# A change to a kernel

A Trainium2 kernel in raw Bass. Each change is traced through the code before it is run; then its result is given, and at the end why.

## The inputs

From the reference program:

~~~python
kernel_name = 'mk_seq_postln_d2_jaxref_r8_c44c4c'
~~~

The reference program's inputs, by name, type and shape:

~~~text
L0_attn_x: float32 [4, 512, 128]
L0_attn_Wq: float32 [128, 512]
L0_attn_Wkv: float32 [128, 1024]
L0_attn_Wout: float32 [512, 128]
L0_attn_lambda_q1: float32 [32]
L0_attn_lambda_k1: float32 [32]
L0_attn_lambda_q2: float32 [32]
L0_attn_lambda_k2: float32 [32]
L0_attn_gamma: float32 [64]
L0_ffn_input_patterns: float32 [1024, 128]
L0_ffn_process_input_weights: float32 [512, 1024]
L0_ffn_process_values: float32 [512, 64]
L0_ffn_output_input_weights: float32 [1024, 64]
L0_ffn_output_patterns: float32 [1024, 128]
L1_attn_W_in: float32 [128, 384]
L1_attn_b_in: float32 [384]
L1_attn_W_out: float32 [128, 128]
L1_attn_b_out: float32 [128]
L1_attn_gamma: float32 [128]
L1_attn_beta: float32 [128]
L1_ffn_router_w: float32 [8, 128]
L1_ffn_w_fc: float32 [8, 512, 128]
L1_ffn_w_proj: float32 [8, 128, 512]
L1_ffn_shared_fc: float32 [512, 128]
L1_ffn_shared_proj: float32 [128, 512]
~~~

## The kernel

This version passes the check below. Parts that the changes do not touch are left out, as marked.

~~~python
from contextlib import ExitStack
import math
import numpy as np
import concourse.bass as bass
from concourse import mybir
F32 = mybir.dt.float32
F16 = mybir.dt.float16
ALU = mybir.AluOpType
ACT = mybir.ActivationFunctionType
AX = mybir.AxisListType
P = 128
D = 128
B = 4
S = 512
# ... lines 15 to 25 left out
N_IN, N_PROC, N_OUT, D_PV = 1024, 512, 1024, 64
# ... lines 27 to 33 left out
    def __init__(self, eng, sem, base=0):
        self.eng, self.sem, self.base, self.n = eng, sem, base, 0
# ... lines 36 to 39 left out
class Plan0:
    LEAD, TURN = 2, 4
    def __init__(self):
        self.G, self.N = 4 * B, 32 * B
        self.first = [("qk", 0), ("qk", 1), ("v", 0, 0), ("v", 0, 1)]
        self.order, self.extra = list(self.first), {}
# ... lines 46 to 74 left out
def attention0(nc, M):
    A, PS = Plan0(), M.PS
# ... lines 77 to 81 left out
    def sem(name):
        return ctx.enter_context(nc.semaphore(f"l0_{name}"))
    with ctx:
# ... lines 85 to 106 left out
        ms = sem("ms")
# ... lines 108 to 113 left out
        def part(g, low, k):
            return M.qk[:, g % 2, low, k, :]
# ... lines 116 to 119 left out
        def _(sp):
# ... lines 121 to 141 left out
        def _(pe):
            def slot(use):
                last = A.last_user(use)
                if last is not None:
                    if last[0] == "sc":
                        pe.wait_ge(exp_done, last[1] + 1)
                    elif last[0] == "qk":
                        pe.wait_ge(lo_done, last[1] + 1)
                    else:
                        pe.wait_ge(v_out, 2 * last[1] + last[2] + 1)
                return A.bank(use)
            def project(use):
                bank = slot(use)
                if use[0] == "qk":
                    g = use[1]
                    b, hp = g // 4, g % 4
                    pe.wait_ge(x_in[b], 16)
                    if g == 0:
                        pe.wait_ge(w_first, 16)
                    elif g == 1:
                        pe.wait_ge(w_in, 16 * (M.n_l0 + 1))
                    for k in range(2):
                        mm = pe.matmul(PS[:, bank + k, :], M.Wqk[:, hp, k, :], M.xT[:, b * S:(b + 1) * S], start=True, stop=True)
                else:
                    b, half = use[1:]
                    pe.wait_ge(x_in[b], 16)
                    for i in range(2):
                        t = b * S + (2 * half + i) * P
                        mm = pe.matmul(PS[:, bank + i, :], M.xT[:, t:t + P], M.Wv[:], start=True, stop=True)
                mm.then_inc(projected, 1)
# ... lines 172 to 187 left out
            def product(g, kt):
# ... lines 189 to 195 left out
                for j in range(2):
                    mm = pe.matmul(PS[64 * j:64 * j + 64, 7, :], M.V0[b % 2][:, kt, P * hp + DV0 * j:P * hp + DV0 * (j + 1)],
                                   M.turned[:, g % 2, j, kt, :], start=(kt == 0), stop=(kt == 3), skip_group_check=True)
                mm.then_inc(pv_done, 1)
            for use in A.first:
                project(use)
            for n in range(-A.LEAD, END + 8):
# ... lines 203 to 209 left out
                if n == N + A.TURN + 1:
# ... lines 211 to 216 left out
                    for i, b in enumerate((0, 1, 2)):
# ... lines 218 to 221 left out
                        for h in range(H0 // 2):
                            mm = pe.matmul(PS[32 * h:32 * h + 32, 4, :], M.blk[:, 32 * b:32 * b + 32], M.sqb[b][:, h, :],
                                           start=(b == 0), stop=(b == 2), skip_group_check=True)
                    mm.then_inc(ms, 1)
                if n in A.extra:
                    project(A.extra[n])
        @block.scalar
        def _(act):
            def high(use):
                g, bank = use[1], A.bank(use)
                act.wait_ge(projected, A.count[use])
                if g >= 2:
                    act.wait_ge(stack_in[(g - 2) % 4], 96 * ((g - 2) // 4 + 1))
                nc.scalar.activation(M.qk[:, g % 2, 0], PS[:, bank:bank + 2, :], ACT.Copy, scale=scale).then_inc(hi_done, 1)
# ... lines 236 to 254 left out
            for use in A.first:
                if use[0] == "qk":
                    high(use)
            act.wait_ge(own, 2)
            nc.scalar.activation(M.lams[:, 2:4], M.lams[:, 0:2], ACT.Exp).then_inc(lam_e, 1)
            for n in range(END + 9):
# ... lines 261 to 263 left out
                if use is not None and use[0] == "qk":
                    high(use)
# ... lines 266 to 268 left out
                if n == N + 1:
                    act.wait_ge(scored, N)
                    act.wait_ge(o_out, 8)
                    nc.scalar.activation(M.sqb[1], M.o[:, :, S:2 * S], ACT.Square).then_inc(sq_act, 1)
                if n == N + A.TURN:
# ... lines 274 to 276 left out
                    act.wait_ge(ms, 1)
# ... lines 278 to 284 left out
        def _(dve):
            def low(use):
                g, bank = use[1], A.bank(use)
                dve.wait_ge(hi_done, g + 1)
                if g >= 2:
                    dve.wait_ge(stack_in[(g - 2) % 4], 96 * ((g - 2) // 4 + 1))
                nc.vector.scalar_tensor_tensor(out=M.qk[:, g % 2, 1], in0=PS[:, bank:bank + 2, :], scalar=scale,
                                               in1=M.qk[:, g % 2, 0], op0=ALU.mult, op1=ALU.subtract).then_inc(lo_done, 1)
# ... lines 293 to 313 left out
            def join(n):
                dve.wait_ge(factor, n // 2 + 1)
                a, c = (M.Pr[:, (2 * n + i) % PRING, :] for i in range(2))
                nc.vector.scalar_tensor_tensor(out=a, in0=c, scalar=M.cc[:, n % 8:n % 8 + 1], in1=a,
                                               op0=ALU.mult, op1=ALU.add).then_inc(joined, 1)
            link = Links(dve, own)
            low(("qk", 0))
# ... lines 321 to 323 left out
            link(nc.vector.tensor_reduce(M.lams[:, 0:2], M.lamp[:], AX.X, ALU.add))
            low(("qk", 1))
# ... lines 326 to 331 left out
            link(nc.vector.tensor_scalar(M.nlam[:], M.lams[:, 4:5], -LAMBDA_INIT, None, ALU.add))
            for n in range(N + 1):
# ... lines 334 to 340 left out
                if use is not None:
                    if use[0] == "qk":
                        low(use)
# ... lines 344 to 351 left out
            for b in (0, 2):
                dve.wait_ge(o_out, 4 * b + 4)
                o = M.o[:, :, b * S:(b + 1) * S]
                nc.vector.tensor_tensor(M.sqb[b], o, o, ALU.mult).then_inc(prep, 1)
            dve.wait_ge(M.pre, 16 * M.n_pre)
            nc.vector.tensor_scalar(M.pat16[:, 0, :], M.patT, WSCALE, None, ALU.mult).then_inc(prep, 1)
            for h in range(H0 // 2):
                nc.vector.tensor_scalar(M.Wout[:, h, :], M.Wout[:, h, :], M.gam0[:, 0:1], 1.0 - LAMBDA_INIT, ALU.mult, ALU.mult)
            dve.wait_ge(prep, 4)
            nc.vector.scalar_tensor_tensor(out=M.pat16[:, 1, :], in0=M.patT, scalar=WSCALE, in1=M.pat16[:, 0, :],
                                           op0=ALU.mult, op1=ALU.subtract).then_inc(prep, 1)
            dve.wait_ge(roots, 2)
            nc.vector.tensor_tensor(M.inv[0], M.inv[0], M.s1T, ALU.add).then_inc(prep, 1)
# ... lines 365 to 395 left out
def attention1(nc, M):
    A, PS = Plan1(), M.PS
# ... lines 398 to 400 left out
    def sem(name):
        return ctx.enter_context(nc.semaphore(f"l1_{name}"))
    with ctx:
# ... lines 404 to 428 left out
        def _(sp):
# ... lines 430 to 454 left out
        def _(pool):
            def turn(nb, i, out, own, split):
# ... lines 457 to 462 left out
                nc.gpsimd.tensor_tensor(a, a, r, ALU.add).then_inc(own, 1)
# ... lines 464 to 473 left out
            def take_v(nb):
# ... lines 475 to 479 left out
                nc.gpsimd.tensor_tensor(
# ... lines 481 to 483 left out
                    ALU.add).then_inc(v_in, 1)
# ... lines 485 to 499 left out
            nc.gpsimd.tensor_tensor(M.x[:], M.x[:], M.x[:], ALU.add).then_inc(doubled, 1)
            pool.wait_ge(doubled, 2)
            nc.gpsimd.tensor_tensor(M.x[:], M.x[:], M.bo[:].rearrange("p (o d) -> p o d", o=1).broadcast_to([P, NT, D]),
                                    ALU.add)
            take_v(3)
        @block.tensor
        def _(pe):
# ... lines 507 to 524 left out
            def project(n):
                nb, i = A.early[n]
                bank, taken = A.early_bank(n)
                if taken:
                    pe.wait_ge(proj_out, taken)
                xb = M.xT[:, nb * S:(nb + 1) * S]
                if i < 4:
                    w_ = (M.WinR if i % 2 else M.Win)[:, (i // 2) * D:(i // 2 + 1) * D]
                    mm = pe.matmul(PS[:, bank, :], w_, xb, start=True, stop=True)
                else:
                    for c in range(4):
                        mm = pe.matmul(PS[:, bank, c * D:(c + 1) * D], xb[:, c * P:(c + 1) * P], M.Win[:, 2 * D:3 * D],
                                       start=True, stop=True)
                mm.then_inc(projected, 1)
# ... lines 539 to 546 left out
            def product(k):
# ... lines 548 to 555 left out
                for j in range(J):
                    h = w * J + j
                    mm = pe.matmul(PS[32 * j:32 * j + 32, 7, :], M.V1[b % 2][:, kt, 32 * h:32 * h + 32],
                                   M.Pr[:, (J * k + j) % RING, :], start=(kt == 0), stop=(kt == 3), skip_group_check=True)
                mm.then_inc(pv_done, 1)
            def warm(n, bank):
                for _ in range(n):
                    pe.matmul(PS[:, bank, :], M.wh[:, 0, 0:P], M.wl[:, 0, :], start=True, stop=True)
            for n in range(3):
                project(n)
# ... lines 566 to 568 left out
            for n in range(10):
# ... lines 570 to 573 left out
                project(n + 3)
            for j in range(J):
# ... lines 576 to 579 left out
                if j < 3:
                    project(13 + j)
# ... lines 582 to 604 left out
        def _(act):
            def exp(k, j):
                n = J * k + j
                act.wait_ge(st_ready, n + 1)
                if j == 0 and k >= 4:
                    act.wait_ge(pv_done, k - 3)
                nc.scalar.activation(M.Pr[:, n % RING, :], PS[:, 4 + n % 3, :], ACT.Exp, scale=A.scale).then_inc(exp_done, 1)
            def take_output(g):
                act.wait_ge(pv_done, 4 * (g + 1))
                b, w = g // W, g % W
                if b and w == 0:
                    act.wait_ge(k_split, B - 1)
                    if b >= 2:
                        act.wait_ge(v_in, b + 1)
                nc.scalar.activation(M.o[:, w, b * S:(b + 1) * S], PS[:, 7, :], ACT.Copy).then_inc(o_evac, 1)
            def take_projection(n):
                nb, i = A.early[n]
                act.wait_ge(projected, n + 1)
                if (nb, i) == (1, 4):
                    act.wait_ge(v_in, 1)
                src = PS[:, A.early_bank(n)[0], :]
                if i < 4:
                    col = (0, 2, 1, 3)[i]
                    nc.scalar.activation(raw(nb, i), src, ACT.Identity, bias=M.bqk[:, col:col + 1]).then_inc(proj_out, 1)
                else:
                    nc.scalar.activation(raw(nb, i), src, ACT.Copy).then_inc(proj_out, 1)
            for n in range(13):
                take_projection(n)
            for j in range(J):
                exp(0, j)
                if j < 3:
                    take_projection(13 + j)
            for k in range(K):
                for j in range(J):
                    if k + 1 < K:
                        exp(k + 1, j)
                    if k % 4 == 0 and k and j == 0:
                        take_output(k // 4 - 1)
            take_output(G - 1)
        @block.vector
        def _(dve):
            def reduce(use):
                g, qt, pair = use[1:]
                bank = A.bank(use)
                dve.wait_ge(ready, A.place[use] + 1)
                cols = M.negm[:, g % 2, 8 * pair:8 * pair + 8].rearrange("p (j q) -> p j q", q=4)[:, :, qt]
                nc.vector.tensor_reduce(cols, PS[:, bank:bank + 2, :], AX.X, ALU.max, negate=True).then_inc(freed, 1)
            def take_row(use):
                g = use[1]
                dve.wait_ge(ready, A.place[use] + 1)
                if g >= 2:
                    dve.wait_ge(max_in[g % 2], 16 * (g // 2))
                nc.vector.tensor_copy(M.mrow[g % 2][0:4 * J, :], PS[0:4 * J, A.bank(use), 0:P]).then_inc(freed, 1)
            for use in A.order[:A.step[0]]:
                if use[0] == "sm":
                    reduce(use)
                else:
                    take_row(use)
            for k in range(K):
                for use in A.slots(k):
                    if use[0] == "sm":
                        reduce(use)
                    elif use[0] == "turn":
                        take_row(use)
def spread(ap, n):
    p, a = ap.shape
    return ap.rearrange("p (a o) -> p a o", o=1).broadcast_to([p, a, n])
def l0_output(nc, M):
    PS = M.PS
    HP = H0 // 2
    NTI = N_IN // P
    I32 = mybir.dt.int32
    ctx = ExitStack()
    def sem(name):
        return ctx.enter_context(nc.semaphore(f"out0_{name}"))
    with ctx:
        own = sem("own")
        sq = sem("sq")
        ms = sem("ms")
        rms = sem("rms")
        inv = sem("inv")
# ... lines 686 to 691 stand in the diff
        yT = sem("yT")
        yT_c = sem("yT_c")
        y = sem("y")
        x1 = sem("x1")
        x1T = sem("x1T")
        x_hi = sem("x_hi")
        x_lo = sem("x_lo")
        acts = sem("acts")
        gelu = sem("gelu")
        block = ctx.enter_context(nc.Block())
        @block.sync
        def _(sp):
            M.load_ffn(sp)
        @block.vector
        def _(dve):
            link = Links(dve, own)
            def cut_rest(i):
                dve.wait_ge(cut_hi, i + 1)
                nc.vector.scalar_tensor_tensor(out=M.rest[i], in0=M.cut[i][:, 0, :], scalar=M.blk[:, 128:129], in1=M.inv[i],
                                               op0=ALU.mult, op1=ALU.add).then_inc(rest, 1)
            def stack_parts(i):
                dve.wait_ge(rest, i + 1)
                dve.wait_ge(cut_mid, i + 1)
                nc.vector.scalar_tensor_tensor(out=M.invs[i], in0=M.cut[i][:, 1, :], scalar=M.blk[:, 129:130], in1=M.rest[i],
                                               op0=ALU.mult, op1=ALU.add).then_inc(stacked, 1)
            def invert_last():
                dve.wait_ge(rms, 1)
                link(nc.vector.tensor_tensor(M.inv[1], M.inv[1], M.s1T, ALU.add))
                nc.vector.reciprocal(M.inv[1], M.inv[1]).then_inc(inv, 1)
                dve.wait_ge(inv, 1)
            def norm(b):
                for h in range(HP):
# ... lines 724 to 739 stand in the diff
                for i in range(3):
                    link(nc.vector.scalar_tensor_tensor(out=u, in0=r, scalar=-0.5, in1=v, op0=ALU.mult, op1=ALU.mult))
                    link(nc.vector.tensor_tensor(u, u, r, ALU.mult))
                    link(nc.vector.scalar_tensor_tensor(out=r, in0=u, scalar=1.5, in1=r, op0=ALU.add, op1=ALU.mult))
                for t in range(TPB):
                    i = TPB * b + t
                    ins = nc.vector.tensor_scalar(M.x[:, i, :], M.x[:, i, :], M.mv[:, t, 0:1], M.rstd[:, t:t + 1],
                                                  ALU.subtract, ALU.mult)
                ins.then_inc(x1, 1)
            def low(b):
                dve.wait_ge(x_hi, b + 1)
                nc.vector.tensor_tensor(M.x16[:, 1, b * S:(b + 1) * S], PS[:, 7, :], M.x16[:, 0, b * S:(b + 1) * S],
                                        ALU.subtract).then_inc(x_lo, 1)
            cut_rest(0)
# ... lines 754 to 770 stand in the diff
                if i:
                    act.wait_ge(inv, 1)
                nc.scalar.activation(M.cut[i][:, 0, :], M.inv[i], ACT.Copy).then_inc(cut_hi, 1)
            def middle(i):
                act.wait_ge(rest, i + 1)
                nc.scalar.activation(M.cut[i][:, 1, :], M.rest[i], ACT.Copy).then_inc(cut_mid, 1)
            high(0)
            middle(0)
            nc.scalar.activation(M.sqb[B - 1], M.o[:, :, (B - 1) * S:B * S], ACT.Square).then_inc(sq, 1)
            act.wait_ge(ms, 1)
            nc.scalar.activation(M.inv[1], PS[:, 4, :], ACT.Sqrt).then_inc(rms, 1)
            def take_yT(b):
# ... lines 783 to 804 stand in the diff
                for h in range(first, last):
# ... lines 806 to 865 stand in the diff
    NTI, NTP, NTO = N_IN // P, N_PROC // P, N_OUT // P
    NC = 2 * NX
    LV, CD = 8, 15
    ctx = ExitStack()
    def sem(name):
        return ctx.enter_context(nc.semaphore(f"ffn_{name}"))
    with ctx:
        own = sem("own")
        zeroed = sem("zeroed")
        compared = sem("compared")
        counted = sem("counted")
        equal = sem("equal")
        greater = sem("greater")
        ranked = sem("ranked")
        rep = sem("rep")
        made = sem("made")
        taken = sem("taken")
        PART, LIN, REPT, AGG, LIN3, RES = range(1, 7)
        PART_C, REPT_C, AGG_C, RES_C = range(1, 5)
        lin_g = sem("lin_g")
        rx = sem("rx")
        turning = sem("turning")
        turned = sem("turned")
        high_done = sem("high_done")
        split = sem("split")
        pmax = sem("pmax")
        pexp = sem("pexp")
        prow = sem("prow")
        act3 = sem("act3")
        spreadb = sem("spread")
        var = sem("var")
        std = sem("std")
        std_z = sem("std_z")
        xn = sem("xn")
        xnT = sem("xnT")
        xnT_c = sem("xnT_c")
        w_in = [sem(f"w_in{i}") for i in range(M.NSTAGE)]
        w_hi = sem("w_hi")
        w_lo = sem("w_lo")
        l1_in = sem("l1_in")
        block = ctx.enter_context(nc.Block())
        @block.sync
        def _(sp):
            for c in range(NC):
                if c == M.NSTAGE:
                    M.load_l1(sp, l1_in)
                if c >= M.NSTAGE:
                    sp.wait_ge(w_lo, c - M.NSTAGE + 1)
                M.load_chunk(sp, c).then_inc(w_in[c % M.NSTAGE], 16)
            sp.wait_ge(l1_in, 16 * M.n_l1)
            for n, (dst, parts) in enumerate(M.sides):
                sp.wait_ge(split, n + 1)
                for r, i in enumerate(parts):
                    sp.dma_start(dst[0][r::4, 0, :], M.qk[0::4, 0, i, 0, :]).then_inc(M.set_in[0], 16)
        @block.gpsimd
        def _(pool):
            nc.gpsimd.memset(M.colb[:], 0.0).then_inc(zeroed, 1)
            nc.gpsimd.memset(M.eps2[:], EPS_LN * EPS_LN).then_inc(zeroed, 1)
            pool.wait_ge(made, LIN3)
            nc.gpsimd.memset(M.V[:], 0.0).then_inc(zeroed, 1)
            pool.wait_ge(zeroed, 3)
            nc.gpsimd.memset(M.V[:].rearrange("p k (h e) -> p k h e", e=32)[:, :, :, DH1], 1.0)
        @block.tensor
        def _(pe):
            def count(base):
                for l in range(LV):
                    pe.wait_ge(compared, base + l + 1)
                    for n in range(NTI):
                        mm = pe.matmul(PS[:, 4, 0:B * CD], M.ones16, M.cmp[:, n].rearrange("p b c -> p (b c)"),
                                       start=(n == 0), stop=(n == NTI - 1))
                    mm.then_inc(counted, 1)
            def rank(i):
                pe.wait_ge(equal, i)
                out = PS[:, 5, 0:NTI * B].rearrange("p (n b) -> p n b", b=B)
                pe.matmul(out, M.tri16, M.eq16[:], start=True, stop=False, skip_group_check=True)
                for n in range(NTI - 1):
                    pe.matmul(out[:, n + 1:NTI], M.ones16, M.eq16[:, n:n + 1].broadcast_to([P, NTI - 1 - n, B]),
                              start=False, stop=False, skip_group_check=True)
                pe.wait_ge(greater, i)
                pe.matmul(out, M.ones16, M.gts[:].rearrange("p (o b) -> p o b", o=1).broadcast_to([P, NTI, B]),
                          start=False, stop=True, skip_group_check=True).then_inc(ranked, 1)
# ... lines 947 to 949 left out
            for n in range(NTI):
                j = n % 4
                mm = pe.matmul(PS[32 * j:32 * j + 32, 0, :], M.colb[:, n, :], M.piwT[:, n, :], start=(n < 4), stop=(n >= 4),
                               skip_group_check=True)
# ... lines 954 to 972 left out
            for n in range(NTO):
                j = n % 4
                mm = pe.matmul(PS[32 * j:32 * j + 32, 3, 0:D], M.colb[:, n, :], M.opat[:, n, :], start=(n < 4), stop=(n >= 4),
                               skip_group_check=True)
# ... lines 977 to 981 left out
            def turn_x(b):
                pe.wait_ge(xn, b + 1)
                if b >= 2:
                    pe.wait_ge(xnT_c, b - 1)
                for t in range(TPB):
                    mm = pe.transpose(PS[:, 4 + b % 2, t * P:(t + 1) * P], M.xn[b][:, t, :], M.ident[:])
                mm.then_inc(xnT, 1)
            turn_x(0)
# ... lines 990 to 995 left out
            turn_x(1)
            turn_x(2)
            pe.wait_ge(var, B)
            pe.wait_ge(w_lo, NC)
            for _ in range(10):
                pe.matmul(PS[:, 2, :], M.wh[:, 0, 0:P], M.wl[:, 0, :], start=True, stop=True)
            turn_x(3)
        @block.scalar
        def _(act):
            def high(first, last):
                for c in range(first, last):
                    act.wait_ge(w_in[c % M.NSTAGE], 16 * (c // M.NSTAGE + 1))
                    nc.scalar.activation(M.wh[:, c, :], M.wst[:, c % M.NSTAGE, :], ACT.Copy, scale=WSCALE).then_inc(w_hi, 1)
            high(0, 8)
# ... lines 1010 to 1013 left out
            high(8, 10)
# ... lines 1015 to 1017 left out
            high(10, 14)
# ... lines 1019 to 1024 left out
            high(14, NC)
# ... lines 1026 to 1039 left out
            def norm(b):
                act.wait_ge(rx, b + 1)
                for t in range(TPB):
                    i = TPB * b + t
                    ins = nc.scalar.activation(M.xn[b][:, t, :], M.x[:, i, :], ACT.Identity, scale=M.rx[:, i:i + 1],
                                               bias=M.nbx[:, i:i + 1])
                ins.then_inc(xn, 1)
# ... lines 1047 to 1050 left out
            norm(0)
            root(1)
            take(0)
            norm(1)
            root(2)
            norm(2)
# ... lines 1057 to 1059 left out
            norm(3)
# ... lines 1061 to 1065 left out
        def _(dve):
            link = Links(dve, own)
            def low(c):
                if c < NC:
                    dve.wait_ge(w_hi, c + 1)
                    nc.vector.scalar_tensor_tensor(out=M.wl[:, c, :], in0=M.wst[:, c % M.NSTAGE, :], scalar=WSCALE,
                                                   in1=M.wh[:, c, :], op0=ALU.mult, op1=ALU.subtract).then_inc(w_lo, 1)
            def over(ap, n):
                return ap.rearrange("p (b o) -> p b o", o=1).broadcast_to([P, B, n])
            def select(x, k, i, scale, lows, wait):
                base = LV * (i - 1)
                xb = x.rearrange("p n (b o) -> p n b o", o=1).broadcast_to([P, NTI, B, CD])
                first = M.digits[:, 0, :].bitcast(F32)
                def compare(cand, l):
                    nc.vector.tensor_tensor(M.cmp[:], xb, cand, ALU.is_ge).then_inc(compared, 1)
                    if l >= wait:
                        low(lows + l - wait)
                    dve.wait_ge(counted, base + l + 1)
                def reached(weight, out):
                    link(nc.vector.tensor_scalar(M.hit[:], PS[:, 4, 0:B * CD], float(k), weight, ALU.is_ge, ALU.mult))
                    with nc.allow_low_precision(reason="a digit in place is a whole number of at most 15 times a power of two"):
                        link(nc.vector.tensor_reduce(out, M.hit[:].rearrange("p (b c) -> p b c", c=CD), AX.X, ALU.add))
                compare(first.rearrange("p (a b c) -> p a b c", a=1, b=1).broadcast_to([P, NTI, B, CD]), 0)
# ... lines 1089 to 1097 left out
                for l in range(1, LV):
                    cand = M.cand[:].bitcast(F32).rearrange("p (n b) c -> p n b c", n=1).broadcast_to([P, NTI, B, CD])
# ... lines 1100 to 1102 left out
                    if l >= wait:
                        low(lows + l - wait)
# ... lines 1105 to 1109 left out
                bound = M.word[:].bitcast(F32).rearrange("p (n b) -> p n b", n=1).broadcast_to([P, NTI, B])
                nc.vector.tensor_tensor(M.eq16[:], x, bound, ALU.is_equal).then_inc(equal, 1)
                link(nc.vector.tensor_tensor(M.gt16[:], x, bound, ALU.is_gt))
                with nc.allow_low_precision(reason="counts of at most 8"):
                    nc.vector.tensor_reduce(M.gts[:], M.gt16[:].rearrange("p n b -> p b n"), AX.X, ALU.add).then_inc(greater, 1)
                dve.wait_ge(ranked, i)
                dve.wait_ge(equal, i)
                link(nc.vector.scalar_tensor_tensor(out=M.pick[:], in0=PS[:, 5, 0:NTI * B].rearrange("p (n b) -> p n b", b=B),
                                                    scalar=float(k), in1=M.eq16[:], op0=ALU.is_lt, op1=ALU.mult))
                link(nc.vector.tensor_tensor(M.pick[:], M.pick[:], M.gt16[:], ALU.add))
# ... lines 1120 to 1124 left out
            for c in range(5, 9):
                low(c)
# ... lines 1127 to 1136 left out
            link(nc.vector.tensor_reduce(M.tops[:, 9:10], M.rowb[:], AX.X, ALU.add))
            link(nc.vector.reciprocal(M.tops[:, 10:11], M.tops[:, 9:10]))
            nc.vector.tensor_scalar(M.rowb[:], M.rowb[:], M.tops[:, 10:11], None, ALU.mult).then_inc(prow, 1)
            for c in range(9, 13):
                low(c)
            dve.wait_ge(act3, 1)
            select(M.act3[:], K_OUT, 2, 1.0, 13, 0)
            def add(b):
# ... lines 1145 to 1147 left out
                link(nc.vector.tensor_tensor(x, x, row, ALU.add))
# ... lines 1149 to 1161 left out
            def rotate(i, n, bank, out):
                dve.wait_ge(turning, 2 * i + n + 1)
                return nc.vector.scalar_tensor_tensor(out=out[n], in0=PS[:, bank, :], scalar=M.bqk[:, i + 2 * n:i + 2 * n + 1],
                                                      in1=(M.cos, M.sin)[n][:], op0=ALU.add, op1=ALU.mult)
            def join(i, ins, out):
                link(ins)
                nc.vector.tensor_tensor(out[0], out[0], out[1], ALU.add).then_inc(turned, 1)
# ... lines 1169 to 1172 left out
            add(0)
            factors(0)
            add(1)
            factors(1)
            add(2)
# ... lines 1178 to 1180 left out
            add(3)
# ... lines 1182 to 1189 left out
class Plan2:
# ... lines 1191 to 1195 left out
    def tile(u, first):
        i, r = divmod(u - first, TPB)
# ... lines 1198 to 1207 left out
def experts(nc, M):
    A, PS = Plan2(), M.PS
# ... lines 1210 to 1212 left out
    def sem(name):
        return ctx.enter_context(nc.semaphore(f"moe_{name}"))
    with ctx:
# ... lines 1216 to 1243 left out
        def _(pe):
            def turn_o(t):
                last = t - 2 if t < TPB else t - 1
                if last >= 0:
                    pe.wait_ge(cx, last + 1)
# ... lines 1249 to 1251 left out
            def turn_cx(t):
                pe.wait_ge(cx, t + 1)
                last = t - 2 if t < TPB else t - 1
                if last >= 0:
                    pe.wait_ge(cxT_c, last + 1)
# ... lines 1257 to 1259 left out
            def project_cx(t):
                pe.wait_ge(cxT_c, t + 1)
                last = t - 2 if t < TPB else t - 1
                if last >= 0:
                    pe.wait_ge(y_added, last + 1)
# ... lines 1265 to 1278 left out
            def hidden(n):
# ... lines 1280 to 1286 left out
                xh, xl = M.xTh[:, b * S:(b + 1) * S], M.xTl[:, b * S:(b + 1) * S]
                out = PS[:, n % A.HB, :]
                pe.matmul(out, M.fch[:, cols], xh, start=True, stop=False)
                pe.matmul(out, M.fch[:, cols], xl, start=False, stop=False)
                pe.matmul(out, M.fcl[:, cols], xh, start=False, stop=True).then_inc(h_ready, 1)
            def project(n):
                u, f, e = n % U, n % NF, n // NF
                if f == 0 and e >= A.OB:
                    pe.wait_ge(o_free, e - A.OB + 1)
                pe.wait_ge(lo_done, n + 1)
                hh, hl = M.hh[n % A.Q], M.hl[n % A.Q]
                w = u * D
                for t in range(TPB):
                    out = PS[:, 3 + e % A.OB, t * D:(t + 1) * D]
                    cols = slice(t * P, (t + 1) * P)
                    pe.matmul(out, hh[:, cols], M.prh[:, w:w + D], start=(f == 0 and t == 0), stop=False,
                              skip_group_check=True)
                    pe.matmul(out, hh[:, cols], M.prl[:, w:w + D], start=False, stop=False, skip_group_check=True)
                    mm = pe.matmul(out, hl[:, cols], M.prh[:, w:w + D], start=False, stop=(f == NF - 1 and t == TPB - 1),
                                   skip_group_check=True)
                mm.then_inc(p_done, 1)
# ... lines 1308 to 1319 left out
            for n in range(N):
                if n + A.LEAD < N:
                    hidden(n + A.LEAD)
                project(n)
# ... lines 1324 to 1336 left out
        def _(act):
# ... lines 1338 to 1355 left out
            for n in range(N):
# ... lines 1357 to 1363 left out
                nc.scalar.activation(M.sq[n % A.SB], M.r[n % A.RB], ACT.Square).then_inc(sq_done, 1)
# ... lines 1365 to 1377 left out
        def _(pool):
            for n in range(N):
# ... lines 1380 to 1382 left out
                nc.gpsimd.tensor_copy(M.hh[n % A.Q], M.sq[n % A.SB]).then_inc(hi_done, 1)
        @block.vector
        def _(dve):
# ... lines 1386 to 1394 left out
            def add(t):
                dve.wait_ge(y, t + 1)
                nc.vector.tensor_tensor(M.x[:, t, :], M.x[:, t, :], PS[:, A.y_bank(t), 0:D], ALU.add).then_inc(y_added, 1)
            class Norm:
# ... lines 1399 to 1406 left out
                def step(self):
# ... lines 1408 to 1410 left out
                    link(nc.vector.scalar_tensor_tensor(out=self.r, in0=self.u, scalar=1.5, in1=self.r,
                                                        op0=ALU.add, op1=ALU.mult))
                def guess(self):
# ... lines 1414 to 1416 left out
                    link(nc.vector.tensor_scalar(self.v, self.mv[:, :, 1], EPS_LN, None, ALU.add))
                    link(nc.vector.tensor_scalar(self.r.bitcast(I32), self.v.bitcast(I32), -0.5, 1597463007.0,
                                                 ALU.mult, ALU.add))
# ... lines 1420 to 1432 left out
            def weigh(b, part):
# ... lines 1434 to 1443 left out
                elif part == 1:
                    dve.wait_ge(lexp, b + 1)
                    link(nc.vector.tensor_reduce(one, prob, AX.X, ALU.add))
# ... lines 1447 to 1452 left out
                elif part == 3:
                    link(nc.vector.tensor_tensor(M.gt[:], M.gt[:], M.eq[:], ALU.add))
                    link(nc.vector.tensor_reduce(kept, M.gt[:], AX.X, ALU.add))
                    link(nc.vector.scalar_tensor_tensor(out=kept, in0=kept, scalar=1.5, in1=prob, op0=ALU.is_lt, op1=ALU.mult))
                else:
                    link(nc.vector.tensor_reduce(one, kept, AX.X, ALU.add))
# ... lines 1459 to 1462 left out
            def combine(e):
# ... lines 1464 to 1466 left out
                for t in range(TPB):
                    prev = M.acc[b % 2][:, t, :] if i else M.x[:, TPB * b + t, :]
                    ins = nc.vector.scalar_tensor_tensor(out=M.acc[b % 2][:, t, :], in0=PS[:, 3 + e % A.OB, t * D:(t + 1) * D],
                                                         scalar=M.comb[:, TPB * b + t, i:i + 1], in1=prev,
                                                         op0=ALU.mult, op1=ALU.add)
# ... lines 1472 to 1477 left out
            def finish(b):
                if b >= 2:
                    dve.wait_ge(y_out[b % 2], 16 * (b // 2))
                after.scale(lambda t: M.y[b % 2][:, t, :], acc_of(b), y_ready)
            link(nc.vector.memset(M.comb[:], 1.0 / WSCALE))
            divide(0)
            for t in range(TPB):
                if t + 1 < TPB:
                    divide(t + 1)
                add(t)
# ... lines 1488 to 1495 left out
            for n in range(N):
# ... lines 1497 to 1500 left out
                nc.vector.tensor_tensor(M.hl[n % A.Q], M.sq[n % A.SB], M.hh[n % A.Q], ALU.subtract).then_inc(lo_done, 1)
# ... lines 1502 to 1506 left out
                if b:
# ... lines 1508 to 1514 left out
                    elif u == 15:
                        finish(b - 1)
                if n >= NF + 1 and u % NF == 1:
                    combine(n // NF - 1)
                if b + 1 < B:
                    if A.tile(u, 2) is not None:
                        divide(TPB * (b + 1) + A.tile(u, 2))
                    if A.tile(u, 8) is not None:
                        add(TPB * (b + 1) + A.tile(u, 8))
# ... lines 1524 to 1544 left out
            finish(B - 1)
        @block.sync
        def _(sp):
# ... lines 1548 to 1554 left out
def build(nc, I, out, debug=None):
    M = Memory()
    M.out_dram = out
    with ExitStack() as ctx:
# ... lines 1559 to 1562 left out
        M.PS = ctx.enter_context(nc.psum_tensor("PS", [P, 8, BANK], F32))
        M.xT_dram = I["xT"]
        M.x = sb("x_tokens", [P, NT, D])
        M.xT = sb("x_transposed", [P, T])
        M.ident = sb("ident", [P, P])
        M.eps = sb("eps", [P, 1])
        M.stats = sb("stats", [P, NT, 6])
        M.mv = sb("mv", [P, NT, 2])
        M.std = sb("std", [P, NT])
        M.rstd = sb("rstd", [P, NT])
        M.Qs = sb("q_stack", [P, NQK, S], F16)
        M.Ks = sb("k_stack", [P, NQK, S], F16)
        M.Pr = sb("exp_ring", [P, PRING, S])
        M.qk = sb("qk_parts", [P, 2, 4, 2, S], F16)
        M.V = sb("V", [P, 4, 512])
        M.Vn = sb("V_next", [P, 4, 512])
        M.negm = sb("neg_max", [P, 2, 16])
        M.mrow = [sb(f"max_row{i}", [16, P], F16) for i in range(2)]
        M.actsum = sb("actsum", [P, N_IN // P, B])
        M.ffn_in = ctx.enter_context(nc.semaphore("ffn_in"))
        M.pre = ctx.enter_context(nc.semaphore("out0_in"))
        M.set_in = [ctx.enter_context(nc.semaphore(f"l1_set_in{i}")) for i in range(2)]
        M.stack_in = [ctx.enter_context(nc.semaphore(f"l1_stack_in{i}")) for i in range(B)]
        M.piwT = M.qk[:].rearrange("p h a b c -> p (h a b c)").bitcast(F32).rearrange("p (n c) -> p n c", c=N_PROC)
        with ExitStack() as l0:
# ... lines 1588 to 1605 left out
            M.pat16 = sb0("pat_halves", [P, 2, N_IN], F16)
            M.blk, M.spread = sb0("blk", [P, 4 * 32 + 2]), sb0("spread", [P, B, H0 // 2, P], mybir.dt.bfloat16)
            M.Wout = M.Wv[:].rearrange("p (h n) -> p h n", n=D)
            stacks = [a[:].rearrange("p a b -> p (a b)").bitcast(F32) for a in (M.Qs, M.Ks)]
            M.sqb = [stacks[b // 2][:, 2048 * (b % 2):2048 * (b % 2 + 1)].rearrange("p (h q) -> p h q", h=4) for b in range(B)]
            vn, vv = (v[:].rearrange("p a b -> p (a b)") for v in (M.V, M.Vn))
            M.patT, M.oiwT = vn[:, 0:N_IN], vn[:, N_IN:2 * N_IN]
            def load_output(sp):
                pairs = [(M.x[:], I["x"].rearrange("(t p) d -> p t d", p=P)), (M.gam0[:], I["gamma0"]),
                         (M.Wout, I["Wout"].rearrange("(h p) n -> p h n", p=P)), (M.patT, I["patT"]), (M.blk[:], I["blk"]),
# ... lines 1616 to 1626 left out
            M.yT = [spare[:, 512 * i:512 * i + 512] for i in range(2)]
            M.x16 = spare[:, 4096:4096 + T].bitcast(F16).rearrange("p (k t) -> p k t", k=2)
# ... lines 1629 to 1642 left out
        if debug == "x1":
            return M
        with ExitStack() as l1:
# ... lines 1646 to 1703 left out
            with ExitStack() as l1a:
# ... lines 1705 to 1718 left out
                with ExitStack() as po:
# ... lines 1720 to 1730 left out
                    M.sq = [ring[:, (3 + i) * S:(4 + i) * S] for i in range(Plan2.SB)]
# ... lines 1732 to 1740 left out
def kernel(**inputs):
# ... lines 1742 to 1764 left out
    blk = np.zeros((P, 4 * 32 + 2), np.float32)
    by_set = blk[:, 0:128].reshape(2, DV0, B, 4, 2 * B)
# ... lines 1767 to 1770 left out
    blk[:, 128] = np.where(row_set == 0, 0.0, -1.0)
    blk[:, 129] = np.where(row_set == 2, -1.0, 0.0)
# ... lines 1773 to 1789 left out
    arrays = {
        "x": laid(x), "xT": laid(x.T),
        "Wqk": laid(np.stack([by_chunk(row("L0_attn_Wq")), by_chunk(Wkv[:, :512])], axis=2)), "Wv": laid(Wkv[:, 512:]),
        "spread": spread_rows,
         "Wout": row("L0_attn_Wout"),
# ... lines 1795 to 1808 left out
        "ident": np.eye(P, dtype=np.float32), "eps": np.full((P, 1), EPS_LN, np.float32), "blk": blk, "sel": sel, "digits": digits, "counters": counters,
# ... lines 1810 to 1822 left out
~~~

## The check

Each version is built for the chip and then run in the instruction-level simulator with its race detector on. The run must end, and the outputs must be finite and agree with the reference within bounds. A version can fail by a data race, a semaphore race, a deadlock, NaN or inf, wrong values, a read of memory that it has not written, or a refusal by the build. The simulator fills memory that was never written with NaN and refuses most reads of bytes that still belong to an earlier tile.

## Change 1, to the kernel above

~~~diff
--- before.py
+++ after.py
@@ -686,6 +686,7 @@
         cut_hi = sem("cut_hi")
         cut_mid = sem("cut_mid")
         rest = sem("rest")
+        y_taken = sem("y_taken")
         stacked = sem("stacked")
         spr = sem("spr")
         normed = sem("normed")
@@ -724,16 +725,18 @@
                     o = M.o[:, h, b * S:(b + 1) * S]
                     dve.wait_ge(spr, HP * b + h + 1)
                     nc.vector.tensor_tensor(o, o, PS[:, 2 + h % 2, :], ALU.mult).then_inc(normed, 1)
-            def finish(b):
+            def begin(b):
                 x = M.x[:, TPB * b:TPB * (b + 1), :]
                 dve.wait_ge(y, b + 1)
-                link(nc.vector.tensor_tensor(x, x, PS[:, 5, :].rearrange("p (t d) -> p t d", d=D), ALU.add))
+                nc.vector.tensor_tensor(x, x, PS[:, 5, :].rearrange("p (t d) -> p t d", d=D), ALU.add).then_inc(y_taken, 1)
+                dve.wait_ge(y_taken, b + 1)
                 for t in range(TPB):
                     ins = nc.vector.bn_stats(M.stats[:, t, :], M.x[:, TPB * b + t, :])
                 link(ins)
                 for t in range(TPB):
                     ins = nc.vector.bn_aggr(M.mv[:, t, :], M.stats[:, t, :])
                 link(ins)
+            def finish(b):
                 v, r, u = M.std[:, 0:TPB], M.rstd[:, 0:TPB], M.std[:, TPB:2 * TPB]
                 link(nc.vector.tensor_scalar(v, M.mv[:, 0:TPB, 1], EPS_LN, None, ALU.add))
                 link(nc.vector.tensor_scalar(r.bitcast(I32), v.bitcast(I32), -0.5, 1597463007.0, ALU.mult, ALU.add))
@@ -754,17 +757,23 @@
             stack_parts(0)
             norm(0)
             norm(1)
-            for b in range(B):
-                finish(b)
-                if 1 <= b and b + 1 < B:
-                    norm(b + 1)
-                if b == 1:
-                    cut_rest(1)
-                low(b)
-                if b == 0:
-                    invert_last()
-                if b == 1:
-                    stack_parts(1)
+            begin(0)
+            finish(0)
+            begin(1)
+            low(0)
+            finish(1)
+            norm(2)
+            low(1)
+            invert_last()
+            cut_rest(1)
+            begin(2)
+            finish(2)
+            stack_parts(1)
+            norm(3)
+            low(2)
+            begin(3)
+            finish(3)
+            low(3)
         @block.scalar
         def _(act):
             def high(i):
@@ -783,22 +792,25 @@
                 act.wait_ge(yT, b + 1)
                 nc.scalar.activation(M.yT[b % 2], PS[:, 6, :], ACT.Copy).then_inc(yT_c, 1)
             take_yT(0)
+            take_yT(1)
             for b in range(B):
-                if b + 1 < B:
-                    take_yT(b + 1)
                 act.wait_ge(x1T, b + 1)
                 nc.scalar.activation(M.x16[:, 0, b * S:(b + 1) * S], PS[:, 7, :], ACT.Copy).then_inc(x_hi, 1)
-                if b == 1:
-                    middle(1)
                 for n in range(NTI):
+                    if b == 1 and n == 3:
+                        take_yT(2)
+                    if b == 1 and n == 5:
+                        high(1)
+                    if b == 1 and n == 7:
+                        middle(1)
+                    if b == 2 and n == 5:
+                        take_yT(3)
                     i = b * NTI + n
                     act.wait_ge(acts, i + 1)
                     if i >= 2:
                         act.wait_ge(gelu, i - 1)
                     nc.scalar.activation(M.junk[i % 2], PS[:, i % 2, :], ACT.Gelu, scale=1.0 / WSCALE,
                                          accum_out=M.actsum[:, n, b:b + 1]).then_inc(gelu, 1)
-                if b == 0:
-                    high(1)
         @block.tensor
         def _(pe):
             def spread_factors(b, first=0, last=HP):
@@ -806,60 +818,87 @@
                     if HP * b + h >= 2:
                         pe.wait_ge(normed, HP * b + h - 1)
                     pe.matmul(PS[:, 2 + h % 2, :], M.spread[:, b, h, :], M.invs[b // 3], start=True, stop=True).then_inc(spr, 1)
-            def project(b):
-                if b >= 1:
+            def project(b, h):
+                if h == 0 and b >= 1:
                     pe.wait_ge(yT_c, b)
-                for h in range(HP):
-                    pe.wait_ge(normed, HP * b + h + 1)
-                    mm = pe.matmul(PS[:, 6, :], M.Wout[:, h, :], M.o[:, h, b * S:(b + 1) * S],
-                                   start=(h == 0), stop=(h == HP - 1))
-                mm.then_inc(yT, 1)
+                pe.wait_ge(normed, HP * b + h + 1)
+                mm = pe.matmul(PS[:, 6, :], M.Wout[:, h, :], M.o[:, h, b * S:(b + 1) * S],
+                               start=(h == 0), stop=(h == HP - 1))
+                if h == HP - 1:
+                    mm.then_inc(yT, 1)
             def turn_y(b):
                 pe.wait_ge(yT_c, b + 1)
                 if b >= 1:
-                    pe.wait_ge(x1, b)
+                    pe.wait_ge(y_taken, b)
                 for t in range(TPB):
                     mm = pe.transpose(PS[:, 5, t * P:(t + 1) * P], M.yT[b % 2][:, t * P:(t + 1) * P], M.ident[:])
                 mm.then_inc(y, 1)
-            pe.wait_ge(stacked, 1)
-            spread_factors(0)
-            pe.wait_ge(sq, 1)
-            for h in range(HP):
-                mm = pe.matmul(PS[32 * h:32 * h + 32, 4, :], M.blk[:, 32 * (B - 1):32 * B], M.sqb[B - 1][:, h, :],
-                               start=True, stop=True, skip_group_check=True)
-            mm.then_inc(ms, 1)
-            project(0)
-            spread_factors(1, 0, 2)
-            turn_y(0)
-            for b in range(B):
-                if b + 1 < B:
-                    spread_factors(b + 1, 2)
-                    project(b + 1)
+            def turn_x(b):
                 pe.wait_ge(x1, b + 1)
                 if b >= 1:
                     pe.wait_ge(x_lo, b)
                 for t in range(TPB):
                     mm = pe.transpose(PS[:, 7, t * P:(t + 1) * P], M.x[:, TPB * b + t, :], M.ident[:])
                 mm.then_inc(x1T, 1)
-                if b + 1 < B:
-                    turn_y(b + 1)
-                xh, xl = (M.x16[:, i, b * S:(b + 1) * S] for i in range(2))
-                for n in range(NTI):
-                    i = b * NTI + n
-                    if n == NTI - 2 and b + 2 < B:
-                        if b + 2 == B - 1:
-                            pe.wait_ge(stacked, 2)
-                        spread_factors(b + 2, 0, 2)
-                    if i >= 2:
-                        pe.wait_ge(gelu, i - 1)
-                    ph, pl = (M.pat16[:, k, n * P:(n + 1) * P] for k in range(2))
-                    if n == 0:
-                        pe.wait_ge(x_hi, b + 1)
-                    pe.matmul(PS[:, i % 2, :], ph, xh, start=True, stop=False)
-                    pe.matmul(PS[:, i % 2, :], pl, xh, start=False, stop=False)
-                    if n == 0:
-                        pe.wait_ge(x_lo, b + 1)
-                    pe.matmul(PS[:, i % 2, :], ph, xl, start=False, stop=True).then_inc(acts, 1)
+            def pattern(b, n):
+                i = b * NTI + n
+                xh, xl = (M.x16[:, k, b * S:(b + 1) * S] for k in range(2))
+                ph, pl = (M.pat16[:, k, n * P:(n + 1) * P] for k in range(2))
+                if i >= 2:
+                    pe.wait_ge(gelu, i - 1)
+                if n == 0:
+                    pe.wait_ge(x_hi, b + 1)
+                pe.matmul(PS[:, i % 2, :], ph, xh, start=True, stop=False)
+                pe.matmul(PS[:, i % 2, :], pl, xh, start=False, stop=False)
+                if n == 0:
+                    pe.wait_ge(x_lo, b + 1)
+                pe.matmul(PS[:, i % 2, :], ph, xl, start=False, stop=True).then_inc(acts, 1)
+            for _ in range(14):
+                pe.matmul(PS[:, 7, :], M.pat16[:, 0, 0:P], M.pat16[:, 1, 0:S], start=True, stop=True)
+            pe.wait_ge(stacked, 1)
+            spread_factors(0)
+            project(0, 0)
+            project(0, 1)
+            spread_factors(1, 0, 1)
+            project(0, 2)
+            spread_factors(1, 1, 2)
+            project(0, 3)
+            pe.wait_ge(sq, 1)
+            for h in range(HP):
+                mm = pe.matmul(PS[32 * h:32 * h + 32, 4, :], M.blk[:, 32 * (B - 1):32 * B], M.sqb[B - 1][:, h, :],
+                               start=True, stop=True, skip_group_check=True)
+            mm.then_inc(ms, 1)
+            turn_y(0)
+            spread_factors(1, 2)
+            for h in range(HP):
+                project(1, h)
+            spread_factors(2, 0, 2)
+            turn_y(1)
+            turn_x(0)
+            for n in range(NTI):
+                pattern(0, n)
+            spread_factors(2, 2)
+            turn_x(1)
+            for h in range(HP):
+                project(2, h)
+            for n in range(NTI):
+                pattern(1, n)
+                if n == 3:
+                    turn_y(2)
+            pe.wait_ge(stacked, 2)
+            spread_factors(3, 0, 2)
+            turn_x(2)
+            for n in range(NTI):
+                pattern(2, n)
+                if n == 0:
+                    spread_factors(3, 2)
+                if n in (1, 2, 3, 4):
+                    project(3, n - 1)
+                if n == 6:
+                    turn_y(3)
+            turn_x(3)
+            for n in range(NTI):
+                pattern(3, n)
             pe.wait_ge(M.ffn_in, 16 * M.n_ffn)
 def ffn(nc, M):
     PS = M.PS
~~~

### Trace

1. The diff, in its order.
 - New semaphore `y_taken`.
 - DVE: old `finish(b)` splits into `begin(b)` (bank 5 into `M.x`, `M.stats`, `M.mv`) and `finish(b)` (`M.std`, `M.rstd`, `M.x`, `x1`).
 - DVE: the loop over b becomes a straight list of `begin`, `finish`, `low`, `norm`, `invert_last`, `cut_rest(1)`, `stack_parts(1)`.
 - ACT: `take_yT(1)` is hoisted; `take_yT(2)`, `high(1)`, `middle(1)` and `take_yT(3)` move inside the Gelu loops.
 - PE: `project(b, h)` goes per h, `turn_y` waits on `y_taken`, `turn_x` and `pattern` become functions, 14 warm matmuls write bank 7, and the order is written out by hand (banks 0 to 7; `spr`, `normed`, `yT`, `y`, `x1T`, `acts`).

2. `y_taken`. The only increment is in `begin`, on DVE: `.then_inc(y_taken, 1)`, then `dve.wait_ge(y_taken, b + 1)`. It counts 1 to 4. The PE waits for b at `turn_y(b)`, b = 1 to 3. Does bank 5 get overwritten too soon? The only DVE reader of bank 5 is that `tensor_tensor`, whose completion is what is counted, so the old and stronger `x1` wait is not needed for bank 5. Closed.

3. `M.stats` and `M.mv` across the split. `begin(1)` comes after `finish(0)`, whose mean operands `M.mv[:, t, 0:1]` are read by instructions ahead of it on the same in-order engine. `begin(1)` also waits for its own add before it writes anything there. Between `begin` and `finish` there is never another `begin`: the list reads begin(0) finish(0), begin(1) low(0) finish(1), begin(2) finish(2), begin(3) finish(3). `low` does not touch `mv`. The values survive.

4. Warm matmuls: `pe.matmul(PS[:, 7, :], M.pat16[:, 0, 0:P], M.pat16[:, 1, 0:S], ...)`. Are both halves written? In attention0 DVE writes `M.pat16[:, 0, :]` and then `M.pat16[:, 1, :]`, in the earlier block. The next writer of bank 7 is `turn_x(0)` on the same queue; the Trainium skill's tensor-engine page states that matmuls start and complete in program order. `[128,128]` by `[128,512]` fp16 fills one bank, which is legal.

5. Opening run, HP = 4 (`sqb` has h=4).
 - `spread_factors(0)`: h=2 waits normed >= 1, h=3 waits >= 2; DVE `norm(0)` supplies 1 to 4 as spr reaches 1 to 4.
 - `project(0, 0..3)` waits normed 1 to 4; `spread_factors(1, 0, 1)` waits 3 and `(1, 1, 2)` waits 4. spr is now 6, yT is 1.
 - ACT: `high(0)`, `middle(0)`, Square gives sq = 1. PE raises ms; ACT Sqrt raises rms, then `take_yT(0)` gives yT_c = 1.
 - `turn_y(0)` gives y = 1. `spread_factors(1, 2)` needs normed 5 and 6, which `norm(1)` gives from spr 5 and 6. `project(1, 0..3)` gives yT = 2.
 - `spread_factors(2, 0, 2)` needs normed 7 and 8; spr becomes 10.
 - `turn_y(1)` needs yT_c >= 2 (ACT `take_yT(1)`, next in its queue) and y_taken >= 1 (`begin(0)`, right after `norm(1)`). It runs.

6. b = 0 patterns. `turn_x(0)` needs x1 >= 1 from `finish(0)`. ACT raises x_hi = 1. `pattern(0, 0)` waits x_lo >= 1; DVE gets there after `begin(1)`, which needs y >= 2, already raised by `turn_y(1)`. The eight patterns run against the Gelus.

7. b = 1. `spread_factors(2, 2)` needs normed 9 and 10 from `norm(2)` (spr 9 and 10 already given), so spr = 12. `turn_x(1)` needs x1 >= 2 and x_lo >= 1. `project(2, h)` gives yT = 3. `pattern(1, 0)` needs x_lo >= 2: `low(1)` follows `norm(2)`, whose last wait is spr >= 12, reached before `pattern(1, 0)`. It runs.
 - Is `turn_y(2)` stuck? It follows `pattern(1, 3)` and needs yT_c >= 3; ACT runs `take_yT(2)` before Gelu n = 3, and yT = 3 was raised. y_taken >= 2 comes from `begin(1)`. It runs.
 - DVE `invert_last` has rms and gives inv = 1; ACT `high(1)` before n = 5 gives cut_hi = 2; `cut_rest(1)` gives rest = 2; `middle(1)` before n = 7 gives cut_mid = 2. `begin(2)` has y = 3; `finish(2)` gives x1 = 3; `stack_parts(1)` gives stacked = 2. No cycle so far.

8. b = 2. PE: `pe.wait_ge(stacked, 2)`, then `spread_factors(3, 0, 2)`, waiting normed >= 11 and >= 12, both there. spr becomes 14. `turn_x(2)` has x1 = 3 and x_lo = 2, giving x1T = 3. ACT raises x_hi = 3.
 - `pattern(2, 0)`: i = 16, gelu >= 15 met, then `if n == 0: pe.wait_ge(x_lo, b + 1)`, so x_lo >= 3.
 - Can DVE supply the third x_lo? Its queue reads `stack_parts(1)`, `norm(3)`, `low(2)`. `norm(3)` runs `for h in range(HP)` with `dve.wait_ge(spr, HP * b + h + 1)`: 13, 14, 15, 16. The first two pass.
 - Who raises spr to 15? Only the `.then_inc(spr, 1)` in `spread_factors`, and h = 2, 3 of b = 3 belong to `spread_factors(3, 2)`, which stands under `pattern(2, n)` with `if n == 0:`. That is after `pattern(2, 0)` on the PE.
 - So PE waits on x_lo = 3 inside `pattern(2, 0)`; DVE waits on spr = 15 inside `norm(3)`, ahead of `low(2)`. The values stay at x_lo = 2 and spr = 14.

9. Could anything else move it? No other engine increments spr or x_lo. PE cannot pass its own wait: the skill's reorder window only pulls LDWEIGHTS ahead, and the wanted increment is on a matmul. ACT has x_hi = 3 and then waits acts >= 17, which `pattern(2, 0)`'s last matmul would raise; it frees nobody. `normed` is 14, which is not what PE awaits. The cycle is independent of timing.

10. Other places, briefly. `M.yT[0]` rewritten by `take_yT(2)` is guarded by yT >= 3, raised behind `turn_y(0)` on the in-order PE. Bank 6 is guarded by the h == 0 wait on yT_c. Bank 7 in `turn_x` is guarded by x_lo, which follows x_hi. No race was found in the part that runs.

11. Forecast: everything through b = 1 closes, and then PE and DVE block each other at `pattern(2, 0)` and `norm(3)` on every schedule. The version should stop as a deadlock.

Verdict before the run: it deadlocks (chance of passing: 3 in 100).

### Result

The version deadlocked.

~~~text
DeadlockException: Deadlock detected!
simulate(): machine quiescent with 29 timeline(s) still parked — deadlock:
  core 0 I-3599: parked on SemWait { wait: SyncWait { sync_type: semaphore, id: 150, ant_name: Some("out0_spr"), wait_mode: sem_ge_imm, wait_value: Some(15), wait_reg: None }, receive_overhead_ns: 7 }
  core 0 I-3716: parked on SemWait { wait: SyncWait { sync_type: semaphore, id: 159, ant_name: Some("out0_acts"), wait_mode: sem_ge_imm, wait_value: Some(17), wait_reg: None }, receive_overhead_ns: 4 }
  core 0 I-3947: parked on SemWait { wait: SyncWait { sync_type: semaphore, id: 158, ant_name: Some("out0_x_lo"), wait_mode: sem_ge_imm, wait_value: Some(3), wait_reg: None }, receive_overhead_ns: 29 }
[cut]
~~~

## Trying a fix

Step 8 holds: `out0_spr` at 15 is the DVE's wait in `norm(3)`, `out0_x_lo` at 3 the PE's in `pattern(2, 0)`, and `out0_acts` at 17 the ACT's behind it; the rest is cut. Putting `low(2)` ahead of `norm(3)` keeps the PE order.

~~~diff
--- before.py
+++ after.py
@@ -770,6 +770,6 @@
             finish(2)
             stack_parts(1)
+            low(2)
             norm(3)
-            low(2)
             begin(3)
             finish(3)
~~~

`low(2)` needs only `x_hi` at 3, which follows `turn_x(2)` and nothing in `norm(3)`. Then `pattern(2, 0)` completes, `spread_factors(3, 2)` finds `normed` at 13 and 14, and `spr` reaches 16. `project(3, 3)` precedes `turn_y(3)`, and `take_yT(3)` needs no later Gelu, so the tail also closes. Bank 7 keeps its `x_lo` guard. The remaining risk is a fault in the part that has not yet run, including later left-out lines. Chance of passing: 90 in 100.

The patched version passed the check.

The run confirms that with `low(2)` ahead of `norm(3)` the rest of the program ends with right outputs; it was not run on a chip. The patch cures the fault. It gives up the overlap in which the first two products of `norm(3)` could run before `low(2)`'s wait for `x_hi`. Calling `spread_factors(3, 2)` before `pattern(2, 0)` is another place to mend, which no run tested.

## Why change 1 failed

The rule comes from the code: each queue meets its waits in order, so two queues block each other when the increment that each one needs lies behind the wait at which the other one stands. Before the change the PE ran `spread_factors(b + 1, 2)` ahead of `turn_x`'s work and the wait for `x_lo`, so `norm(b + 1)` could finish before `low(b)`. A chip would hang as well (not run): the Trainium skill's page on debugging hangs names an unsatisfiable set of semaphore waits as a cause.

The trace in hindsight. The forecast was right, and by the real cause. Steps 8 and 9 decided it and hold: the count of spread matmuls issued before `pattern(2, 0)`, and the place of `low(2)` in the DVE list. The patched version keeps the PE order and the rest of the DVE list, so its pass agrees with steps 5 to 7 finding no cycle there. Step 4 took the write of `pat16` from printed lines of attention0, while the end of that block is left out. The trace named no second fault, and the run showed none.

To carry over. When a change orders two engines' queues by hand, count for each wait how many increments the other queue has issued before it reaches a wait that this queue has yet to release; a helper that loops over several waits must not stand ahead of the increment that releases the rest of its producers.
